# A change to a kernel

A Trainium2 kernel in raw Bass. Each change is traced through the code before it is run; then its result is given, and at the end why.

## The inputs

The reference program's inputs, by name, type and shape:

~~~text
x: float32 [8, 256, 256]
ctx_2048: float32 [8, 64, 256]
mask_Bx1xSxS2_ff0: float32 [8, 1, 256, 64]
mask_BxS2_ik0: int32 [8, 64]
L0_xattn_Wq: float32 [256, 256]
L0_xattn_bq: float32 [256]
L0_xattn_Wk: float32 [256, 64]
L0_xattn_bk: float32 [64]
L0_xattn_Wv: float32 [256, 64]
L0_xattn_bv: float32 [64]
L0_xattn_Wo: float32 [256, 256]
L0_xattn_bo: float32 [256]
L0_xattn_gamma: float32 [256]
L0_xattn_beta: float32 [256]
L1_xattn_q_w: float32 [256, 256]
L1_xattn_q_b: float32 [256]
L1_xattn_kv_w: float32 [256, 512]
L1_xattn_kv_b: float32 [512]
L1_xattn_out_w: float32 [256, 256]
L1_xattn_out_b: float32 [256]
L1_xattn_postnorm_w: float32 [256]
L1_xattn_mlp_w1: float32 [256, 1024]
L1_xattn_mlp_b1: float32 [1024]
L1_xattn_mlp_w2: float32 [1024, 256]
L1_xattn_mlp_b2: float32 [256]
L2_xattn_w_q: float32 [256, 256]
L2_xattn_w_k: float32 [256, 256]
L2_xattn_w_v: float32 [256, 256]
L2_xattn_w_o: float32 [256, 256]
L2_xattn_alpha: float32 []
L3_xattn_ln1_scale: float32 [256]
L3_xattn_ln1_offset: float32 [256]
L3_xattn_wq1: float32 [256, 2048]
L3_xattn_bq1: float32 [2048]
L3_xattn_wk1: float32 [256, 2048]
L3_xattn_bk1: float32 [2048]
L3_xattn_wv1: float32 [256, 2048]
L3_xattn_bv1: float32 [2048]
L3_xattn_wo1: float32 [2048, 256]
L3_xattn_bo1: float32 [256]
L3_xattn_bias_k1: float32 [1, 1, 16, 128]
L3_xattn_bias_v1: float32 [1, 1, 16, 128]
L3_xattn_ln2_scale: float32 [256]
L3_xattn_ln2_offset: float32 [256]
L3_xattn_wq2: float32 [256, 2048]
L3_xattn_bq2: float32 [2048]
L3_xattn_wk2: float32 [256, 2048]
L3_xattn_bk2: float32 [2048]
L3_xattn_wv2: float32 [256, 2048]
L3_xattn_bv2: float32 [2048]
L3_xattn_wo2: float32 [2048, 256]
L3_xattn_bo2: float32 [256]
L3_xattn_bias_k2: float32 [1, 1, 16, 128]
L3_xattn_bias_v2: float32 [1, 1, 16, 128]
L3_xattn_ln_mlp_scale: float32 [256]
L3_xattn_ln_mlp_offset: float32 [256]
L3_xattn_w_fc1: float32 [256, 1024]
L3_xattn_b_fc1: float32 [1024]
L3_xattn_w_fc2: float32 [1024, 256]
L3_xattn_b_fc2: float32 [256]
~~~

## The kernel

This version passes the check below. Parts that the changes do not touch are left out, as marked.

~~~python
from contextlib import ExitStack
import numpy as np
import concourse.bass as bass
from concourse import mybir
F32 = mybir.dt.float32
I32 = mybir.dt.int32
F32R = mybir.dt.float32r
BF16 = mybir.dt.bfloat16
ALU = mybir.AluOpType
ACT = mybir.ActivationFunctionType
X = mybir.AxisListType.X
PARTS = ((0, 0), (0, 1), (1, 0))
# ... lines 13 to 18 left out
P = 128
D = 256
KT = D // P
B = 8
S = 256
SC = 64
QT_B = S // P
NQ = B * QT_B
T = B * S
C = B * SC
HALF = P // 2
H0, G0, D0 = 32, 8, 8
SCALE0 = float(1.0 / np.sqrt(np.float32(D0)))
EPS0 = 1e-6
H1, D1 = 16, 16
QUADS, PIECES, UNITS = H1 // 4, 5, 2 * H1
# ... lines 35 to 42 left out
QC = CH // P
# ... lines 44 to 58 left out
W0 = dict(wq=(0, 512), wk=(512, 512), wo=(1024, 512), wv=(1536, 128))
# ... lines 60 to 65 left out
        self.sem, self.steps, self.per, self.k = sem(name), list(steps), len(steps), 0
        assert len(set(self.steps)) == self.per, name
    def now(self, i, step):
        return (i + 1) * self.per + (self.steps.index(step) + 1)
# ... lines 70 to 79 left out
        self.sem, self.per, self.seed = sem(name), per, per + 1
        owned.append(self)
    def at(self, i, k=0):
# ... lines 83 to 87 left out
        self.sem, self.per, self.seed = earlier.sem, per, earlier.end(iterations)
# ... lines 89 to 93 left out
def build(nc, io, out):
    ctx = ExitStack()
    with ctx:
# ... lines 97 to 100 left out
        ps = ctx.enter_context(nc.psum_tensor("ps", [P, 8, 512], F32))
# ... lines 102 to 107 left out
        ident = cst[:, 0:P]
        def const(name, k=0):
            return cst[:, CONST[name][0] + k:CONST[name][0] + k + 1]
        def pvec(name, kt):
            c = VECS.index(name) * KT + kt
            return vec[:, c:c + 1]
# ... lines 114 to 116 left out
        def prow(name):
            k = ROWS.index(name)
            return row1[:, k, :] if k < len(ROWS) - 3 else row3[:, k - (len(ROWS) - 3), :]
        def wt(tile, cols, name):
            a, n = cols[name]
            return tile[:, a:a + n].rearrange("p (k n) -> p k n", k=KT)
        upto2 = ExitStack()
        row1 = sb("row1", [P, len(ROWS) - 3, D], where=upto2)
        early = ExitStack()
        xT = sb("xT", [P, KT, T], where=early)
# ... lines 127 to 132 left out
        w0 = sb("w0", [P, 1664], where=l0)
# ... lines 134 to 138 left out
        qp0 = [sb(f"qp0_{n}", [P, KT, S], F32R, where=l0) for n in ("high", "low")]
        kp0 = [sb(f"kp0_{n}", [P, KT, 4 * SC], F32R, where=l0) for n in ("high", "low")]
        p0 = [sb(f"p0_{u}", [P, 1024], where=l0) for u in range(4)]
        mx0 = [sb(f"mx0_{u}", [P, H0 // 2], where=l0) for u in range(4)]
        pT0 = [sb(f"pT0_{t}", [P, 8, P], where=l0) for t in range(2)]
        oT0 = [sb(f"oT0_{t}", [P, 2 * P], where=l0) for t in range(2)]
        ri0 = sb("ri0", [P, H0], where=l0)
        ao0 = sb("ao0", [P, D], where=l0)
        aoT0 = sb("aoT0", [P, KT, P], where=l0)
        xb0 = [sb(f"xb0_{t}", [P, D], where=l0) for t in range(2)]
        y0 = sb("y0", [P, D], where=l0)
        st0 = sb("st0", [P, 6], where=l0)
        mv0 = [sb(f"mv0_{t}", [P, 4], where=l0) for t in range(2)]
        xn0 = [sb(f"xn0_{t}", [P, D], where=l0) for t in range(2)]
        xg0 = sb("xg0", [P, D], where=l0)
# ... lines 154 to 169 left out
        t1 = {n: sb(f"{n}1", [P, KT, S], where=l1) for n in "qk"}
        pt1 = {n: [sb(f"{n}p1_{t}", [P, 3, KT, S], BF16, where=l1) for t in range(2)] for n in "qk"}
        oz1 = sb("oz1", [3 * H1, KEYS1], BF16, where=l1)
        l1p = ExitStack()
        tc1 = sb("tc1", [P, KT, C], where=l1p)
        pc1 = sb("pc1", [P, 3, KT, C], BF16, where=l1p)
# ... lines 176 to 183 left out
            part = lambda name, shape: [sb(f"{name}{m}_{c}", shape, F32R, where=where) for c in ("high", "low")]
# ... lines 185 to 224 left out
        cp3 = [sb(f"cp3_{n}", [P, KT, C], F32R, where=prep) for n in ("high", "low")]
        wh3 = [sb(f"wh3_{t}", [P, SPLIT], F32R, where=prep) for t in range(2)]
        wl3 = [sb(f"wl3_{t}", [P, SPLIT], F32R, where=prep) for t in range(2)]
        kh = [sb(f"kh_{n}", [P, C], F32R, where=prep) for n in ("high", "low")]
        vh = [sb(f"vh_{n}", [P, C], F32R, where=prep) for n in ("high", "low")]
# ... lines 230 to 258 left out
        pdv = Steps(sem, "prep_dve", ["ones", "k0", "v0", "m1", "v1"])
# ... lines 260 to 265 left out
        E0 = tallies("l0_pe", own_pe, q=1, scores=4, turned_a=4, turned_b=4, values=4, heads=4, heads_turned=2, projected=2, normed_turned=2)
        A0 = tallies("l0_act", own_act, q_high=1, heads_out=4, weights=4, high=4, heads_turned=2, normed_turned=2)
        D0t = tallies("l0_dve", own_dve, q_low=1, masked=4, maxima=4, inverse=2, heads=2, sums=2, stats=2,
                      mean=2, eps=2, normed=2)
        G0s = tallies("l0_pool", own_pool, k_high=1, k_low=1, shifted=4, root=2, scaled=2, rows=2, bias=2)
        E1 = tallies("l1_pe", own_pe, k_ctx=1, q=1, k=1, v=1, scores=UNITS, max_turned=1, pieces=QUADS * PIECES, heads=QUADS,
                     heads_back=2, heads_turned=1, projected=1, normed_turned=1)
        A1 = tallies("l1_act", own_act, q=1, k=1, q_high=1, k_high=1, v=1, max_high=1, weights=QUADS * PIECES, heads=QUADS,
                     heads_turned=1, normed_turned=1, k_ctx=1, k_ctx_high=1)
        D1t = tallies("l1_dve", own_dve, maxima=UNITS, max_low=1, inverse=2, heads=2, sums=1, squares=2,
                      mean=1, normed=1)
        G1 = tallies("l1_pool", own_pool, k_ctx_rest=1, k_ctx_mid=1, k_ctx_low=1, rows=2, values_zero=2, values_ones=2, q_rest=1, k_rest=1, q_mid=1, k_mid=1, q_low=1, k_low=1, values=1,
# ... lines 278 to 288 left out
        DM = [mlp_counts(D1t, B, h_low=("maxima", FT), wa_low=("inverse", 4), wb_high=("squares", 4), x_high=("sums", 1),
                         stats=("heads", QC), mean=("mean", QC), eps=("normed", QC), normed=("max_low", QC))]
        DM[0].update(mlp_counts(G1, B, first=("k_ctx_rest", QC), rows=("k_ctx_mid", QC)))
        GM = [mlp_counts(G1, B, x_low=("q_low", 1), wb_low=("k_low", 4), root=("root", QC), xb=("bias", QC))]
        for of, steps in ((EM, dict(up=FT, down=QC, turned=QC)), (AM, dict(gelu=FT, h_high=FT, xc=QC, wa_high=4)),
                          (DM, dict(h_low=FT, wa_low=4, wb_high=4, x_high=1, stats=QC, mean=QC, eps=QC, normed=QC, first=QC, rows=QC)),
                          (GM, dict(x_low=1, wb_low=4, root=QC, xb=QC))):
# ... lines 296 to 298 left out
        E2 = mlp_counts(E1, B, keys=("q", 1), keys_q=("k", 1), values=("v", 1), values_out=("max_turned", 2), turned=("pieces", 1),
                        scores=("heads_turned", 1), weights_turned=("projected", 1), out=("normed_turned", 1))
# ... lines 301 to 312 left out
        E3 = tallies("attn_pe", own_pe, normed=2, scores=2, turned_a=2, turned_b=2, turned_bias=2, out=2)
# ... lines 314 to 320 left out
        def feed(a, i, k):
            s = 2 * i + k - FEED
            if not a or s < 0:
                return []
            out = [("N", s), ("A", s)] if s < QC else []
            out += [("T", s - 1), ("a", s - 1)] if 1 <= s <= QC else []
            out += [("X", 0)] if s == QC else []
            out += [("x", 0)] if s == QC + 1 else []
            out += [("C", s - QC), ("c", s - QC)] if QC <= s < QC + 4 else []
            return out
        def settle(eng):
            eng.nop(nofuse=True)
        q_parts = nc.dram_tensor("q_parts", (B, 3 * KT, P, S), BF16, kind="Internal").ap()
        bias_rows = nc.dram_tensor("bias_rows", (2, H3, BIAS_ROWS, C), BF16, kind="Internal").ap()
        k_parts = nc.dram_tensor("k_parts", (B, 3 * KT, P, KEYS1), BF16, kind="Internal").ap()
# ... lines 336 to 347 stand in the diff
                "T P U P U t V P U P U W P U h J w j P U P U P U P U P U U V M h m r").split()
        assert [SLOT.count(x) for x in "UPVh"] == [UNITS, QUADS * PIECES, QUADS, QUADS]
        OF_BATCH = dict(U=1, P=0, Q=3, K=3, W=1, T=-1, J=-1, N=-2, M=1, q=3, k=3, w=1, t=-1, j=-1, n=-2, m=1, r=-1,
                        B0=-1, B1=-1, b0=-1, b1=-1)
        EARLY = 2
        SLOTS = range(EARLY - 3, B + 2)
        def slot(n):
            out = []
            for at, step in enumerate(SLOT):
                k = SLOT[:at].count(step)
                if step in "Vh":
                    quad = QUADS * n + k - 1
# ... lines 360 to 389 left out
            def wait(t, i, k=0):
                sp.wait_ge(t.sem, t.at(i, k))
                settle(sp)
# ... lines 393 to 478 left out
        def _(pe):
            mm, tr = nc.tensor.matmul, nc.tensor.transpose
# ... lines 481 to 497 left out
            last.then_inc(ppe.sem, ppe.did("v0"))
            pe.wait_ge(dma_k, 32)
            pe.wait_ge(dma_xT0, 16)
            def wait(t, i, k=0):
                pe.wait_ge(t.sem, t.at(i, k))
            def keys_ctx1():
                pe.wait_ge(dma_w1, 16)
                for mt in range(KT):
                    for kt in range(KT):
                        last = mm(ps[:, 4 + mt, :], wt(w1, W1, "wk")[:, kt, mt * P:(mt + 1) * P], cT[:, kt, :],
                                  start=kt == 0, stop=kt == KT - 1)
                last.then_inc(E1["k_ctx"].sem, 1)
            def queries0(i):
                for mt in range(KT):
                    for kt in range(KT):
                        last = mm(ps[:, 7, mt * S:(mt + 1) * S], wt(w0, W0, "wq")[:, kt, mt * P:(mt + 1) * P],
                                  xT[:, kt, bass.ds(i * S, S)], start=kt == 0, stop=kt == KT - 1)
                last.then_inc(E0["q"].sem, 1)
            def scores0(i, u):
# ... lines 517 to 526 left out
                last.then_inc(E0["scores"].sem, 1)
            def turn0(i, u):
                wait(A0["weights"], i, u)
                wait(A0["high"], i, u - 1)
                for half, name in ((0, "a"), (1, "b")):
                    if half:
                        wait(A0["heads_out"], i, u - 1)
                    for n in range(4):
                        blk = 4 * half + n
                        last = tr(ps[:, 4 + half, n * P:(n + 1) * P], p0[u][:, blk * P:(blk + 1) * P], ident)
                    last.then_inc(E0[f"turned_{name}"].sem, 1)
            def values0(i, u):
                wait(A0["high"], i, u)
                for c in range(2):
                    for j in range(4):
                        blk = 8 * (u % 2) + 4 * c + j
                        g = 4 * ((blk // 2) % 2) + blk // 4
                        last = mm(ps[32 * j:32 * j + 32, 5, c * P:(c + 1) * P],
                                  vbd[:, i * G0 + g, :, :].rearrange("p h d -> p (h d)"), pT0[u % 2][:, 4 * c + j, :], start=True, stop=True)
                last.then_inc(E0["values"].sem, 1)
            def heads0(i, k):
                wait(A0["heads_out"], i, k)
                if k % 2 == 0:
                    wait(D0t["heads"], i, k // 2 - 1)
# ... lines 551 to 588 stand in the diff
                        x = xT[:, kt, i * S:(i + 1) * S]
                        lhs, rhs = ((x[:, half * P:(half + 1) * P], wt(w1, W1, "wv")[:, kt, :]) if name == "v" else
                                    (wt(w1, W1, "w" + name)[:, kt, half * P:(half + 1) * P], x))
                        last = mm(ps[:, bank, half * S:(half + 1) * S], lhs, rhs, start=kt == 0, stop=kt == KT - 1)
                last.then_inc(E1[name].sem, 1)
            def early1(i):
                wait(D0t["masked"], B - 1, 2 + i)
                project1(i, "q", 2 * i)
                project1(i, "k", 2 * i + 1)
            def values_ctx1():
                wait(A1["q"], EARLY - 1)
                wait(A1["k"], EARLY - 1)
                for b in range(B):
                    for hf in range(2):
                        for kt in range(KT):
                            last = mm(ps[HALF * hf:HALF * (hf + 1), b // 2, (b % 2) * D:(b % 2 + 1) * D],
# ... lines 605 to 631 stand in the diff
                    pe.wait_ge(dma_rows, 9 * 16)
                    wait(G1["mask"], i)
                wait(D1t["maxima"], i, u - 2)
                if i == 0 and u < 2:
                    pe.wait_ge(pdv.sem, pdv.now(0, "v1"))
                h, t = u // 2, u % 2
                mm(ps[:, u % 2, 0:KEYS1], qs1[i % 3][0:MASK_ROW + 1, h, t * P:(t + 1) * P], ks1[i % 3][0:MASK_ROW + 1, h, :],
                   start=True, stop=True).then_inc(E1["scores"].sem, 1)
            def piece1(i, p):
                g, r = p // PIECES, p % PIECES
                if p == 0:
                    pe.wait_ge(dma_max, 64 * (i + 1))
                    if i == 0:
                        pe.wait_ge(pdv.sem, pdv.now(0, "v1"))
                wait(A1["weights"], i, p - 3)
# ... lines 647 to 669 left out
                last.then_inc(E1["heads"].sem, 1)
# ... lines 671 to 686 left out
                last.then_inc(E1["projected"].sem, 1)
# ... lines 688 to 752 left out
                last.then_inc(EM[1]["turned"].sem, 1)
# ... lines 754 to 801 left out
                    last.then_inc(E2["turned"].sem, 1)
# ... lines 803 to 808 left out
                    last.then_inc(E2["scores"].sem, 1)
# ... lines 810 to 818 left out
            def mlp_down(m, w, i, first):
# ... lines 820 to 822 left out
                for f in range(FT):
# ... lines 824 to 831 left out
                    for t in tiles:
                        high, low = (h[:, f, t * P:(t + 1) * P] for h in w["h"])
# ... lines 834 to 842 left out
                            pe.wait_ge(D3t["rows"].sem, attn_end(D3t["rows"], 1))
# ... lines 844 to 848 left out
            pe.wait_ge(A1["normed_turned"].sem, A1["normed_turned"].end(B))
            pe.wait_ge(D1t["normed"].sem, D1t["normed"].end(B))
# ... lines 851 to 876 left out
                last.then_inc(EH["scores"].sem, 1)
# ... lines 878 to 901 left out
                last.then_inc(EH["bias"].sem, 1)
# ... lines 903 to 920 left out
            def attend(a):
                def wait(t, i, k):
                    pe.wait_ge(t.sem, t.at(i, k + a * B * t.per))
# ... lines 924 to 930 left out
                    last.then_inc(E3["normed"].sem, 1)
                def scores(i, k, first=False):
# ... lines 933 to 950 left out
                    last.then_inc(E3["scores"].sem, 1)
                def turn(i, k):
# ... lines 953 to 1002 left out
                    pe.wait_ge(D3t["rows"].sem, attn_end(D3t["rows"], 0))
# ... lines 1004 to 1011 left out
            pe.wait_ge(D3t["shifted_bias"].sem, attn_end(D3t["shifted_bias"], 1))
            mlp_products(1, m3)
        @block.scalar
        def _(act):
            def copy(o, x, bias=0.0, scale=1.0):
                return nc.scalar.activation(o, x, ACT.Identity, bias=bias, scale=scale)
            def exp(o, x, bias=0.0, scale=1.0):
                return nc.scalar.activation(o, x, ACT.Exp, bias=bias, scale=scale)
            for s in own_act:
                act.sem_inc(s.sem, s.seed)
            def wait(t, i, k=0):
                act.wait_ge(t.sem, t.at(i, k))
# ... lines 1024 to 1042 stand in the diff
            def own1(i, kind, bank):
                wait(E1[kind], i)
                if i:
                    wait(G1[f"{kind}_low"], i - 1)
                for mt in range(KT):
                    last = copy(t1[kind][:, mt, :], ps[:, bank, mt * S:(mt + 1) * S], bias=pvec(f"L1_b{kind}", mt))
                last.then_inc(A1[kind].sem, 1)
                wait(A1[kind], i)
                if i >= 2:
                    act.wait_ge(dma_part[i % 2], 32 * (i // 2))
                copy(pt1[kind][i % 2][:, 0, :, :], t1[kind][:, :, :]).then_inc(A1[f"{kind}_high"].sem, 1)
# ... lines 1054 to 1102 stand in the diff
                wait(E1["pieces"], i, p)
                if quad >= 2:
                    wait(E1["heads"], i, g - 2)
                exp(pT1[quad % 2][r][:, :], ps[:, 2 + (QUADS * PIECES * i + p) % 3, :], scale=SCALE1).then_inc(A1["weights"].sem, 1)
            def heads1(i, g):
                wait(E1["heads"], i, g)
                if i and g == 0:
                    wait(E1["heads_back"], i - 1, 1)
                copy(oT1[:, g, :], ps[:, 5, 0:S]).then_inc(A1["heads"].sem, 1)
            def columns1(step, i, bank, o, **scaled):
                wait(E1[step], i)
                for kt in range(KT):
                    last = copy(o(kt), ps[:, bank, kt * S:(kt + 1) * S], **{name: pvec(v, kt) for name, v in scaled.items()})
                last.then_inc(A1[step].sem, 1)
            def values1(i):
                wait(E1["v"], i)
                if i >= 2:
                    wait(E1["heads"], i - 2, QUADS - 1)
                if i == 0:
                    wait(G1["values_ones"], 0, 1)
                copy(vt1[i % 2][:, 0:2, :, 0:D1], ps[:, 7, :].rearrange("p (t h d) -> p t h d", t=QT_B, h=H1)
                     ).then_inc(A1["v"].sem, 1)
# ... lines 1125 to 1158 left out
            def move2(move, k):
                if move in "kv":
                    step = "keys" if move == "k" else "values"
# ... lines 1162 to 1178 left out
                         ).then_inc(A2["turned"].sem, 1)
# ... lines 1180 to 1211 left out
            act.wait_ge(E1["normed_turned"].sem, E1["normed_turned"].end(B))
            act.wait_ge(D1t["normed"].sem, D1t["normed"].end(B))
# ... lines 1214 to 1230 left out
                last.then_inc(AH["scores"].sem, 1)
# ... lines 1232 to 1262 left out
                def wait(t, i, k):
                    act.wait_ge(t.sem, t.at(i, k + a * B * t.per))
# ... lines 1265 to 1270 left out
                    last.then_inc(A3["normed"].sem, 1)
# ... lines 1272 to 1295 left out
                                act.wait_ge(E3["scores"].sem, E3["scores"].at(B + 3, 1))
# ... lines 1297 to 1314 left out
                    act.wait_ge(D3t["rows"].sem, attn_end(D3t["rows"], 0))
# ... lines 1316 to 1323 left out
        def _(dve):
# ... lines 1325 to 1329 left out
            def step(s, i, name, ins):
# ... lines 1331 to 1340 left out
            def values0():
                dve.wait_ge(ppe.sem, ppe.now(0, "v0"))
                dve.wait_ge(ppo.sem, ppo.now(0, "zeros"))
                for hf in range(2):
                    v.tensor_scalar(vbd[:, :, hf, 0:D0], ps[:, 6, :].rearrange("p (g d) -> p g d", d=D0),
                                    const("half", hf), None, ALU.mult)
                    last = v.tensor_scalar(vbd[:, :, hf, D0:D0 + 1], ones[:, 0:B * G0].unsqueeze(2), const("half", hf), None, ALU.mult)
                last.then_inc(pdv.sem, pdv.did("v0"))
            def mask_row0():
                v.tensor_scalar(mask1[:, :], maski[:, :], 0.0, MASKED, ALU.is_equal, ALU.mult).then_inc(pdv.sem, pdv.did("m1"))
            def values_ctx1():
                dve.wait_ge(ppe.sem, ppe.now(0, "v1"))
                for e in range(2):
                    heads = vc1[:, :, :, :].rearrange("p b (g e r) d -> p (b g) e r d", e=2, r=2)[:, :, e]
                    v.tensor_scalar(heads[:, :, :, D1:D1 + 1],
                                    const("half", e).unsqueeze(2).unsqueeze(3).broadcast_to([P, B * H1 // 4, 2, 1]),
                                    1.0, None, ALU.mult)
                    last = v.tensor_scalar(heads[:, :, :, 0:D1],
                                           ps[:, 0:4, :].rearrange("p k (g e r d) -> p (k g) e r d", e=2, r=2, d=D1)[:, :, e],
                                           const("half", e), None, ALU.mult)
                last.then_inc(pdv.sem, pdv.did("v1"))
            def wait(t, i, k=0):
                dve.wait_ge(t.sem, t.at(i, k))
            def own(t, i, k, ins):
                ins.then_inc(t.sem, 1)
                dve.wait_ge(t.sem, t.at(i, k))
            def queries0(i):
                wait(A0["q_high"], i)
                for mt in range(KT):
                    last = v.scalar_tensor_tensor(qp0[1][:, mt, :], ps[:, 7, mt * S:(mt + 1) * S], pvec("L0_bq", mt),
                                                  qp0[0][:, mt, :].bitcast(F32), ALU.add, ALU.subtract)
                last.then_inc(D0t["q_low"].sem, 1)
            def maxima0(i, u):
                t, hf = u // 2, u % 2
                wait(E0["scores"], i, u)
                wait(E0["turned_b"], i, u - 4)
                p = p0[u][:, :].rearrange("p (h k) -> p h k", k=SC)
                own(D0t["masked"], i, u, v.tensor_tensor(
# ... lines 1379 to 1434 stand in the diff
                if u == 0 and i >= 2:
                    wait(E1["max_turned"], i - 2)
                v.tensor_reduce(nm1[i % 2][:, t, h:h + 1], ps[:, u % 2, 0:KEYS1], X, ALU.max, negate=True
                                ).then_inc(D1t["maxima"].sem, 1)
            def heads_out1(i, t):
                wait(E1["heads_back"], i, t)
                av = ps[:, 6 + t, :].rearrange("p (h d) -> p h d", h=H1)
                own(D1t["inverse"], i, t, v.reciprocal(ri1[:, t, :].unsqueeze(2), av[:, :, D1:D1 + 1]))
                if i:
                    wait(E1["heads_turned"], i - 1)
                v.tensor_tensor(ao1[:, t, :].rearrange("p (h d) -> p h d", h=H1), av[:, :, 0:D1],
                                ri1[:, t, :].unsqueeze(2).broadcast_to([P, H1, D1]), ALU.mult).then_inc(D1t["heads"].sem, 1)
            def residual1(i):
                wait(E1["projected"], i)
                wait(G1["bias"], i)
                own(D1t["sums"], i, 0, v.tensor_tensor(y1[:, :, :], ps[:, 6, :].rearrange("p (t n) -> p t n", t=QT_B), xb1[:, :, :],
                                                       ALU.add))
# ... lines 1452 to 1454 left out
                v.tensor_scalar(ms1[:, 1, :], ms1[:, 0, :], 1.0 / D, EPS1, ALU.mult, ALU.add).then_inc(D1t["mean"].sem, 1)
# ... lines 1456 to 1461 left out
                last.then_inc(D1t["normed"].sem, 1)
# ... lines 1463 to 1487 left out
                v.tensor_scalar(mv[:, 2:3], mv[:, 1:2], EPS3, None, ALU.add).then_inc(DM[1]["eps"].sem, 1)
# ... lines 1489 to 1491 left out
                                ).then_inc(DM[1]["normed"].sem, 1)
# ... lines 1493 to 1509 left out
                    v.reciprocal(sm[:, 2:3], sm[:, 1:2]).then_inc(D2["inverse"].sem, 1)
# ... lines 1511 to 1513 left out
                    v.scalar_tensor_tensor(xr[:, k, :], ps[:, 1, 0:D], sm[:, 2:3], xr[:, k, :], ALU.mult, ALU.add).then_inc(D2["rows"].sem, 1)
# ... lines 1515 to 1546 left out
                        own(DM[m]["first"], i, t, v.tensor_tensor(rows, ps[:, 2 + t, 0:D], w["xb"][t % 2][:, :], ALU.add))
                        v.tensor_tensor(rows, ps[:, 2 + t, D:2 * D], rows, ALU.add).then_inc(DM[m]["rows"].sem, 1)
# ... lines 1549 to 1613 left out
            def attend(a):
                def wait(t, i, k):
                    dve.wait_ge(t.sem, t.at(i, k + a * B * t.per))
# ... lines 1617 to 1621 left out
                def stats(i, k):
# ... lines 1623 to 1627 left out
                    v.tensor_scalar(mv[:, 2:3], mv[:, 1:2], EPS3, None, ALU.add).then_inc(D3t["eps"].sem, 1)
# ... lines 1629 to 1633 left out
                                    ).then_inc(D3t["normed"].sem, 1)
# ... lines 1635 to 1645 left out
                def inverse(i, k):
# ... lines 1647 to 1656 left out
                    v.tensor_tensor(rows(i, k), ps[:, 7, 0:D], xb3[k % 2][:, :], ALU.add).then_inc(D3t["rows"].sem, 1)
# ... lines 1658 to 1678 left out
                def early():
# ... lines 1680 to 1708 left out
        def _(pool):
# ... lines 1710 to 1716 left out
            def root(dst, src):
                return g.tensor_tensor(dst, src, const("minus_half"), ALU.pow)
            def xq(i, t):
                return xr[:, bass.ds(2 * i + t, 1), :].rearrange("p o n -> p (o n)")
            def wait(t, i, k=0):
                pool.wait_ge(t.sem, t.at(i, k))
            def alone1(t, i, k, ins):
                ins.then_inc(t.sem, 1)
                wait(t, i, k)
                settle(pool)
            def parts1(i, kind):
                x, parts = t1[kind][:, :, :], pt1[kind][i % 2]
                wait(A1[f"{kind}_high"], i)
                alone1(G1[f"{kind}_rest"], i, 0, g.tensor_tensor(x, x, parts[:, 0, :, :], ALU.subtract))
                alone1(G1[f"{kind}_mid"], i, 0, g.tensor_copy(parts[:, 1, :, :], x))
                g.tensor_tensor(parts[:, 2, :, :], x, parts[:, 1, :, :], ALU.subtract).then_inc(G1[f"{kind}_low"].sem, 1)
            def keys0(i):
                wait(E0["scores"], i, -1)
                settle(pool)
                k = kbd[:, :, bass.ds(i, 1), :].rearrange("p k o n -> p k (o n)")
                g.tensor_copy(kp0[0][:, :, :], k).then_inc(G0s["k_high"].sem, 1)
                wait(G0s["k_high"], i)
                settle(pool)
                g.tensor_tensor(kp0[1][:, :, :], k, kp0[0][:, :, :].bitcast(F32), ALU.subtract).then_inc(G0s["k_low"].sem, 1)
            def shift0(i, u):
# ... lines 1742 to 1807 stand in the diff
                else:
                    pool.wait_ge(pdv.sem, pdv.now(0, "v1"))
                g.tensor_copy(vt1[i % 2][:, 2, :, 0:D1 + 1], vc1[:, i, :, :]).then_inc(G1["values"].sem, 1)
            def mask_row1(i, *own_work):
                if i >= 3:
                    wait(E1["pieces"], i - 3, QUADS * PIECES - 1)
                wait(*own_work)
                settle(pool)
                alone1(G1["mask"], i, 0, g.tensor_copy(
                    ks1[i % 3][MASK_ROW:MASK_ROW + 1, :, S:KEYS1],
                    mask1[MASK_ROW:MASK_ROW + 1, i * SC:(i + 1) * SC].unsqueeze(1).broadcast_to([1, H1, SC])))
            def bias1(i):
                if i:
                    wait(D1t["sums"], i - 1)
                g.tensor_tensor(xb1[:, :, :], xr[:, QT_B * i:QT_B * (i + 1), :], prow("L1_bo").unsqueeze(1).broadcast_to([P, QT_B, D]),
                                ALU.add).then_inc(G1["bias"].sem, 1)
            def root1(i):
                wait(D1t["mean"], i)
                g.tensor_tensor(ms1[:, 2, :], ms1[:, 1, :], const("minus_half").broadcast_to([P, QT_B]), ALU.pow
                                ).then_inc(G1["root"].sem, 1)
# ... lines 1828 to 1850 left out
                root(mvm[t % 2][:, 3:4], mvm[t % 2][:, 2:3]).then_inc(GM[1]["root"].sem, 1)
            def mlp_input_low(m, w, i):
                wait(DM[m]["x_high"], i)
                high, low = w["x"][i % 2]
# ... lines 1855 to 1875 left out
            pool.wait_ge(E1["normed_turned"].sem, E1["normed_turned"].end(B))
            pool.wait_ge(D1t["normed"].sem, D1t["normed"].end(B))
            pool.wait_ge(A1["normed_turned"].sem, A1["normed_turned"].end(B))
# ... lines 1879 to 1884 left out
            def attend(a):
                def wait(t, i, k):
                    pool.wait_ge(t.sem, t.at(i, k + a * B * t.per))
                def root3(i, k):
                    wait(D3t["eps"], i, k)
                    root(mv3[k % 2][:, 3:4], mv3[k % 2][:, 2:3]).then_inc(G3["root"].sem, 1)
# ... lines 1891 to 1896 left out
                def bias(i, k):
                    wait(D3t["rows"], i, k - 2)
                    settle(pool)
                    g.tensor_tensor(xb3[k % 2][:, :], xq(i, k), prow(f"bo{a + 1}"), ALU.add).then_inc(G3["bias"].sem, 1)
# ... lines 1901 to 1933 left out
                    pool.wait_ge(DM[0]["rows"].sem, DM[0]["rows"].end(NCH))
# ... lines 1935 to 1938 left out
                    pool.wait_ge(D3t["rows"].sem, attn_end(D3t["rows"], 0))
# ... lines 1940 to 1948 left out
def kernel(**inputs):
# ... lines 1950 to 1975 left out
    def heads(n):
# ... lines 1977 to 2013 left out
~~~

## The check

Each version is built for the chip and then run in the instruction-level simulator with its race detector on. The run must end, and the outputs must be finite and agree with the reference within bounds. A version can fail by a data race, a semaphore race, a deadlock, NaN or inf, wrong values, a read of memory that it has not written, or a refusal by the build. The simulator fills memory that was never written with NaN and refuses most reads of bytes that still belong to an earlier tile.

## Change 1, to the kernel above

~~~diff
--- before.py
+++ after.py
@@ -336,12 +336,14 @@
         x_rows = io["x"].rearrange("b (t p) d -> p (b t) d", p=P)
         out_rows = out.rearrange("b (t p) d -> p (b t) d", p=P)
         block = ctx.enter_context(nc.Block())
-        def tail0(slot, first, after):
-            if slot % 2 == 0:
-                of = dict(sums=slot // 2 - 2, heads=slot // 2 - 1)
-            else:
-                of = dict(turned=slot // 2 - 2, projected=slot // 2 - 1)
-            return {step: k for step, k in of.items() if not (first and k < 0) and not (after and k >= 0)}
+        PER_UNIT, PER_TILE = "STVBCOEM", "HPNYXRG"
+        def steps0(order):
+            for turn in range(-3, B + 3):
+                for word in order.split():
+                    step, per = word[0], 4 if word[0] in PER_UNIT else 2 if word[0] in PER_TILE else 1
+                    n = int(word[1:]) + per * turn
+                    if 0 <= n < per * B:
+                        yield step, n // per, n % per
         def context_place(h):
             return (h // 2) % 2, h % 2
         SLOT = ("U U V U U Q U h U q U K U U k N U n P U P U P U P U P U B0 B1 b0 U P U P U V P U P U b1 P U h "
@@ -551,38 +553,26 @@
                 for c in range(2):
                     last = tr(ps[:, 6, (2 * (k % 2) + c) * P:(2 * (k % 2) + c + 1) * P], oT0[k % 2][:, c * P:(c + 1) * P], ident)
                 last.then_inc(E0["heads"].sem, 1)
-            def turn_rows0(t, i, k, rows, ready, before):
-                wait(ready, i, k)
-                if before:
-                    wait(before, i, k - 1)
+            def normed_turned0(i, c):
+                wait(D0t["normed"], i, c)
+                if c == 0 and i and i + 1 < B:
+                    wait(D0t["q_low"], i + 1)
                 for kt in range(KT):
-                    last = tr(ps[:, 7, kt * P:(kt + 1) * P], rows[:, kt * P:(kt + 1) * P], ident)
-                last.then_inc(t.sem, 1)
-            def slot0(i, u, first=False, final=False, after=False):
-                k = tail0(u, first, after)
-                if not after:
-                    turn0(i, u)
-                if not (first and u == 0) and not (after and u):
-                    heads0(i, u - 1)
-                if "turned" in k:
-                    if u == 1 and not (final or after):
-                        wait(D0t["q_low"], i + 1)
-                    turn_rows0(E0["normed_turned"], i, k["turned"], xn0[k["turned"] % 2], D0t["normed"], None)
-                if "projected" in k:
-                    turn_rows0(E0["heads_turned"], i, k["projected"], ao0, D0t["heads"], A0["normed_turned"])
-                if not after and not (final and u >= 1):
-                    scores0(i + (u >= 1), (u + 3) % 4)
-                if not after:
-                    values0(i, u)
-                if "projected" in k:
-                    wait(A0["heads_turned"], i, k["projected"])
-                    for kt in range(KT):
-                        last = mm(ps[:, 7, 0:D], aoT0[:, kt, :], wt(w0, W0, "wo")[:, kt, :], start=kt == 0, stop=kt == KT - 1)
-                    last.then_inc(E0["projected"].sem, 1)
-                if u == 0 and not (final or after):
-                    if not first:
-                        wait(D0t["sums"], i, -2)
-                    queries0(i + 1)
+                    last = tr(ps[:, 7, kt * P:(kt + 1) * P], xn0[c][:, kt * P:(kt + 1) * P], ident)
+                last.then_inc(E0["normed_turned"].sem, 1)
+            def heads_turned0(i, c):
+                wait(D0t["heads"], i, c)
+                wait(A0["normed_turned"], i, c - 1)
+                if i == 0 and c < 2:
+                    wait(D0t["q_low"], 1)
+                for kt in range(KT):
+                    last = tr(ps[:, 7, kt * P:(kt + 1) * P], ao0[:, kt * P:(kt + 1) * P], ident)
+                last.then_inc(E0["heads_turned"].sem, 1)
+            def projected0(i, c):
+                wait(A0["heads_turned"], i, c)
+                for kt in range(KT):
+                    last = mm(ps[:, 7, 0:D], aoT0[:, kt, :], wt(w0, W0, "wo")[:, kt, :], start=kt == 0, stop=kt == KT - 1)
+                last.then_inc(E0["projected"].sem, 1)
             def project1(i, name, bank):
                 for half in range(2):
                     for kt in range(KT):
@@ -605,27 +595,37 @@
                                       cT[:, kt, b * SC:(b + 1) * SC], wt(w1, W1, "wv")[:, kt, :],
                                       start=kt == 0, stop=kt == KT - 1)
                 last.then_inc(ppe.sem, ppe.did("v1"))
-            queries0(0)
-            keys_ctx1()
-            scores0(0, 0)
-            scores0(0, 1)
-            scores0(0, 2)
-            pe.wait_ge(dma_xT, 16)
-            wait(A1["k_ctx"], 0)
-            pe.wait_ge(pdv.sem, pdv.now(0, "v0"))
-            for u in range(4):
-                slot0(0, u, first=True)
-            for i in range(1, B - 1):
-                for u in range(4):
-                    slot0(i, u)
-            for u in range(4):
-                slot0(B - 1, u, final=True)
-                if 1 <= u < 1 + EARLY:
-                    early1(u - 1)
-            for u in range(4):
-                slot0(B, u, after=True)
-                if u == 1:
-                    values_ctx1()
+            for step, i, k in steps0("T1 N-2 S4 V1 H-1 S5 P-1 B0 B1 T2 S6 V2 N-1 T3 H0 S7 V3 P0 T4 Q2 B2 V4 B3"):
+                if step == "Q":
+                    if i == 1:
+                        wait(D0t["q_low"], 0)
+                        pe.wait_ge(dma_xT, 16)
+                    elif i:
+                        wait(D0t["sums"], i - 2, 0)
+                    queries0(i)
+                    if i == 0:
+                        keys_ctx1()
+                elif step == "S":
+                    scores0(i, k)
+                elif step == "T":
+                    if i == k == 0:
+                        wait(A1["k_ctx"], 0)
+                        pe.wait_ge(pdv.sem, pdv.now(0, "v0"))
+                    turn0(i, k)
+                elif step == "V":
+                    values0(i, k)
+                    if i == B - 1 and 1 <= k < 1 + EARLY:
+                        early1(k - 1)
+                    elif i == B - 1 and k == 1 + EARLY:
+                        values_ctx1()
+                elif step == "B":
+                    heads0(i, k)
+                elif step == "H":
+                    heads_turned0(i, k)
+                elif step == "P":
+                    projected0(i, k)
+                elif step == "N":
+                    normed_turned0(i, k)
             def unit1(i, u):
                 if u == 0:
                     pe.wait_ge(dma_stack[i % 3], STACK_DMAS * 16 * (i // 3 + 1))
@@ -1024,19 +1024,17 @@
             act.dma_start(mask0[:, :, :], io["mask0"].rearrange("b o (t p) k -> p (b o t) k", p=P)).then_inc(dma_m, 16)
             act.dma_start(maski[:, :], io["mask1"].partition_broadcast(P)).then_inc(dma_m, 16)
             act.wait_ge(dma_k, 32)
-            wait(E0["q"], 0)
-            for mt in range(KT):
-                last = copy(qp0[0][:, mt, :], ps[:, 7, mt * S:(mt + 1) * S], bias=pvec("L0_bq", mt))
-            last.then_inc(A0["q_high"].sem, 1)
-            act.wait_ge(dma_xT, 16)
-            wait(E1["k_ctx"], 0)
-            for mt in range(KT):
-                last = copy(tc1[:, mt, :], ps[:, 4 + mt, :], bias=pvec("L1_bk", mt))
-            last.then_inc(A1["k_ctx"].sem, 1)
-            wait(A1["k_ctx"], 0)
-            copy(pc1[:, 0, :, :], tc1[:, :, :]).then_inc(A1["k_ctx_high"].sem, 1)
+            def keys_ctx1():
+                act.wait_ge(dma_xT, 16)
+                wait(E1["k_ctx"], 0)
+                for mt in range(KT):
+                    last = copy(tc1[:, mt, :], ps[:, 4 + mt, :], bias=pvec("L1_bk", mt))
+                last.then_inc(A1["k_ctx"].sem, 1)
+                wait(A1["k_ctx"], 0)
+                copy(pc1[:, 0, :, :], tc1[:, :, :]).then_inc(A1["k_ctx_high"].sem, 1)
             def queries0(i):
                 wait(E0["q"], i)
+                wait(E0["scores"], i, -1)
                 for mt in range(KT):
                     last = copy(qp0[0][:, mt, :], ps[:, 7, mt * S:(mt + 1) * S], bias=pvec("L0_bq", mt))
                 last.then_inc(A0["q_high"].sem, 1)
@@ -1054,49 +1052,46 @@
             def weights0(i, u):
                 wait(G0s["shifted"], i, u)
                 exp(p0[u][:, :], p0[u][:, :]).then_inc(A0["weights"].sem, 1)
-            def slot0(i, u, first=False, final=False, after=False):
-                k = tail0(u, first, after)
-                if not after:
-                    wait(E0["values"], i, u - 2)
-                    for half, name in ((0, "a"), (1, "b")):
-                        wait(E0[f"turned_{name}"], i, u)
-                        last = copy(pT0[u % 2][:, 4 * half:4 * half + 4, :], ps[:, 4 + half, :].rearrange("p (k n) -> p k n", k=4))
-                    last.then_inc(A0["high"].sem, 1)
-                if "turned" in k:
-                    c = k["turned"]
-                    wait(E0["normed_turned"], i, c)
-                    for kt in range(KT):
-                        last = copy(xT[:, kt, bass.ds(i * S + c * P, P)], ps[:, 7, kt * P:(kt + 1) * P],
-                                    pvec("L0_beta", kt), pvec("L0_gamma", kt))
-                    last.then_inc(A0["normed_turned"].sem, 1)
-                if "projected" in k:
-                    c = k["projected"]
-                    wait(E0["heads_turned"], i, c)
-                    wait(E0["projected"], i, c - 1)
-                    for kt in range(KT):
-                        last = copy(aoT0[:, kt, :], ps[:, 7, kt * P:(kt + 1) * P], bias=pvec("L0_bv", kt))
-                    last.then_inc(A0["heads_turned"].sem, 1)
-                if not after and not (final and u == 3):
-                    weights0(i + (u == 3), (u + 1) % 4)
-                if not after:
-                    wait(E0["values"], i, u)
-                    wait(E0["heads"], i, u - 2)
-                    copy(oT0[u % 2][:, :], ps[:, 5, 0:2 * P]).then_inc(A0["heads_out"].sem, 1)
-                if u == 0 and not (final or after):
-                    queries0(i + 1)
-            weights0(0, 0)
-            for u in range(4):
-                slot0(0, u, first=True)
-            for i in range(1, B - 1):
-                for u in range(4):
-                    slot0(i, u)
-            for u in range(4):
-                slot0(B - 1, u, final=True)
-                if 1 <= u < 1 + EARLY:
-                    own1(u - 1, "q", 2 * u - 2)
-                    own1(u - 1, "k", 2 * u - 1)
-            for u in range(4):
-                slot0(B, u, after=True)
+            def turned0(i, u):
+                wait(E0["values"], i, u - 2)
+                for half, name in ((0, "a"), (1, "b")):
+                    wait(E0[f"turned_{name}"], i, u)
+                    last = copy(pT0[u % 2][:, 4 * half:4 * half + 4, :], ps[:, 4 + half, :].rearrange("p (k n) -> p k n", k=4))
+                last.then_inc(A0["high"].sem, 1)
+            def heads_out0(i, u):
+                wait(E0["values"], i, u)
+                wait(E0["heads"], i, u - 2)
+                copy(oT0[u % 2][:, :], ps[:, 5, 0:2 * P]).then_inc(A0["heads_out"].sem, 1)
+            def normed_columns0(i, c):
+                wait(E0["normed_turned"], i, c)
+                for kt in range(KT):
+                    last = copy(xT[:, kt, bass.ds(i * S + c * P, P)], ps[:, 7, kt * P:(kt + 1) * P],
+                                pvec("L0_beta", kt), pvec("L0_gamma", kt))
+                last.then_inc(A0["normed_turned"].sem, 1)
+            def heads_columns0(i, c):
+                wait(E0["heads_turned"], i, c)
+                wait(E0["projected"], i, c - 1)
+                for kt in range(KT):
+                    last = copy(aoT0[:, kt, :], ps[:, 7, kt * P:(kt + 1) * P], bias=pvec("L0_bv", kt))
+                last.then_inc(A0["heads_turned"].sem, 1)
+            for step, i, k in steps0("Q1 O0 C1 N-2 H-1 O1 E2 C2 E3 O2 N-1 C3 H0 E4 O3 E5 C4"):
+                if step == "Q":
+                    queries0(i)
+                    if i == 0:
+                        keys_ctx1()
+                elif step == "C":
+                    turned0(i, k)
+                elif step == "E":
+                    weights0(i, k)
+                elif step == "O":
+                    heads_out0(i, k)
+                    if i == B - 1 and 1 <= k < 1 + EARLY:
+                        own1(k - 1, "q", 2 * k - 2)
+                        own1(k - 1, "k", 2 * k - 1)
+                elif step == "N":
+                    normed_columns0(i, k)
+                elif step == "H":
+                    heads_columns0(i, k)
             def weights1(i, p):
                 g, r = p // PIECES, p % PIECES
                 quad = QUADS * i + g
@@ -1379,56 +1374,48 @@
                     p, ps[:, 2 * hf:2 * hf + 2, :].rearrange("p j (h k) -> p (j h) k", k=SC),
                     mask0[:, bass.ds(2 * i + t, 1), :].broadcast_to([P, H0 // 2, SC]), ALU.add))
                 v.tensor_reduce(mx0[u][:, :], p, X, ALU.max).then_inc(D0t["maxima"].sem, 1)
-            def slot0(i, u, first=False, final=False, after=False):
-                k = tail0(u, first, after)
-                if not after and not (final and u >= 2):
-                    maxima0(i + (u >= 2), (u + 2) % 4)
-                if "sums" in k:
-                    c = k["sums"]
-                    t = c % 2
-                    wait(E0["projected"], i, c)
-                    wait(G0s["bias"], i, c)
-                    own(D0t["sums"], i, c, v.tensor_tensor(y0[:, :], ps[:, 7, 0:D], xb0[t][:, :], ALU.add))
-                    own(D0t["stats"], i, c, v.bn_stats(st0[:, :], y0[:, :]))
-                    settle(dve)
-                    own(D0t["mean"], i, c, v.bn_aggr(mv0[t][:, 0:2], st0[:, :]))
-                    v.tensor_scalar(mv0[t][:, 2:3], mv0[t][:, 1:2], EPS0, None, ALU.add).then_inc(D0t["eps"].sem, 1)
-                if "sums" in k:
-                    wait(G0s["root"], i, c)
-                    wait(E0["normed_turned"], i, c - 2)
-                    wait(G0s["scaled"], i, c - 2)
-                    v.tensor_scalar(xn0[t][:, :], y0[:, :], mv0[t][:, 0:1], mv0[t][:, 3:4], ALU.subtract, ALU.mult
-                                    ).then_inc(D0t["normed"].sem, 1)
-                if "heads" in k:
-                    c = k["heads"]
-                    wait(E0["heads"], i, 2 * c + 1)
-                    av = ps[:, 6, :].rearrange("p (h d) -> p h d", d=2 * D0)
-                    own(D0t["inverse"], i, c, v.reciprocal(ri0[:, :].unsqueeze(2), av[:, :, D0:D0 + 1]))
-                    wait(E0["heads_turned"], i, c - 1)
-                    for kt in range(KT):
-                        last = v.tensor_tensor(
-                            ao0[:, kt * P:(kt + 1) * P].rearrange("p (j h d) -> p j h d", j=4, h=4),
-                            av[:, :, 0:D0].rearrange("p (j k h) d -> p j k h d", j=4, k=2)[:, :, kt],
-                            ri0[:, :].rearrange("p (j k h) -> p j k h", j=4, k=2)[:, :, kt].unsqueeze(3).broadcast_to([P, 4, 4, D0]),
-                            ALU.mult)
-                    last.then_inc(D0t["heads"].sem, 1)
-                if u == 0 and not (final or after):
-                    queries0(i + 1)
-            queries0(0)
-            values0()
-            dve.wait_ge(dma_m, 32)
-            maxima0(0, 0)
-            maxima0(0, 1)
-            mask_row0()
-            for u in range(4):
-                slot0(0, u, first=True)
-            for i in range(1, B - 1):
-                for u in range(4):
-                    slot0(i, u)
-            for u in range(4):
-                slot0(B - 1, u, final=True)
-            for u in range(4):
-                slot0(B, u, after=True)
+            def sums0(i, c):
+                wait(E0["projected"], i, c)
+                wait(G0s["bias"], i, c)
+                own(D0t["sums"], i, c, v.tensor_tensor(y0[:, :], ps[:, 7, 0:D], xb0[c][:, :], ALU.add))
+                own(D0t["stats"], i, c, v.bn_stats(st0[:, :], y0[:, :]))
+                settle(dve)
+                own(D0t["mean"], i, c, v.bn_aggr(mv0[c][:, 0:2], st0[:, :]))
+                v.tensor_scalar(mv0[c][:, 2:3], mv0[c][:, 1:2], EPS0, None, ALU.add).then_inc(D0t["eps"].sem, 1)
+            def normed0(i, c):
+                wait(G0s["root"], i, c)
+                wait(E0["normed_turned"], i, c - 2)
+                wait(G0s["scaled"], i, c - 2)
+                v.tensor_scalar(xn0[c][:, :], y0[:, :], mv0[c][:, 0:1], mv0[c][:, 3:4], ALU.subtract, ALU.mult
+                                ).then_inc(D0t["normed"].sem, 1)
+            def heads0(i, c):
+                wait(E0["heads"], i, 2 * c + 1)
+                av = ps[:, 6, :].rearrange("p (h d) -> p h d", d=2 * D0)
+                own(D0t["inverse"], i, c, v.reciprocal(ri0[:, :].unsqueeze(2), av[:, :, D0:D0 + 1]))
+                wait(E0["heads_turned"], i, c - 1)
+                for kt in range(KT):
+                    last = v.tensor_tensor(
+                        ao0[:, kt * P:(kt + 1) * P].rearrange("p (j h d) -> p j h d", j=4, h=4),
+                        av[:, :, 0:D0].rearrange("p (j k h) d -> p j k h d", j=4, k=2)[:, :, kt],
+                        ri0[:, :].rearrange("p (j k h) -> p j k h", j=4, k=2)[:, :, kt].unsqueeze(3).broadcast_to([P, 4, 4, D0]),
+                        ALU.mult)
+                last.then_inc(D0t["heads"].sem, 1)
+            for step, i, k in steps0("N-2 Q1 H-1 M4 Y-1 H0 N-1 M5 M6 Y0 M7"):
+                if step == "Q":
+                    queries0(i)
+                    if i == 0:
+                        values0()
+                        dve.wait_ge(dma_m, 32)
+                elif step == "M":
+                    maxima0(i, k)
+                    if i == 0 and k == 3:
+                        mask_row0()
+                elif step == "H":
+                    heads0(i, k)
+                elif step == "Y":
+                    sums0(i, k)
+                elif step == "N":
+                    normed0(i, k)
             def maxima1(i, u):
                 h, t = u // 2, u % 2
                 wait(E1["scores"], i, u)
@@ -1742,66 +1729,59 @@
                 wait(D0t["maxima"], i, u)
                 p = p0[u][:, :].rearrange("p (h k) -> p h k", k=SC)
                 g.tensor_tensor(p, p, mx0[u][:, :].unsqueeze(2).broadcast_to([P, H0 // 2, SC]), ALU.subtract).then_inc(G0s["shifted"].sem, 1)
-            def slot0(i, u, first=False, final=False, after=False):
-                k = tail0(u, first, after)
-                if u == 1 and not (final or after):
-                    keys0(i + 1)
-                if not after and not (final and u >= 2):
-                    shift0(i + (u >= 2), (u + 2) % 4)
-                if "sums" in k:
-                    c = k["sums"]
-                    wait(D0t["eps"], i, c)
-                    root(mv0[c % 2][:, 3:4], mv0[c % 2][:, 2:3]).then_inc(G0s["root"].sem, 1)
-                if "turned" in k:
-                    c = k["turned"]
-                    wait(D0t["normed"], i, c)
-                    wait(G0s["rows"], i, c - 1)
-                    g.tensor_tensor(xg0[:, :], xn0[c % 2][:, :], prow("L0_gamma"), ALU.mult).then_inc(G0s["scaled"].sem, 1)
-                    wait(G0s["scaled"], i, c)
-                    settle(pool)
-                    g.tensor_tensor(xq(i, c), xg0[:, :], prow("L0_beta"), ALU.add).then_inc(G0s["rows"].sem, 1)
-                if "projected" in k:
-                    c = k["projected"]
-                    wait(D0t["sums"], i, c - 2)
-                    settle(pool)
-                    g.tensor_tensor(xb0[c % 2][:, :], xq(i, c), prow("L0_bo"), ALU.add).then_inc(G0s["bias"].sem, 1)
+            def keys_ctx1():
+                wait(A1["k_ctx_high"], 0)
+                g.tensor_tensor(tc1[:, :, :], tc1[:, :, :], pc1[:, 0, :, :], ALU.subtract).then_inc(G1["k_ctx_rest"].sem, 1)
+                wait(G1["k_ctx_rest"], 0)
+                settle(pool)
+                g.tensor_copy(pc1[:, 1, :, :], tc1[:, :, :]).then_inc(G1["k_ctx_mid"].sem, 1)
+                wait(G1["k_ctx_mid"], 0)
+                settle(pool)
+                g.tensor_tensor(pc1[:, 2, :, :], tc1[:, :, :], pc1[:, 1, :, :], ALU.subtract).then_inc(G1["k_ctx_low"].sem, 1)
+            def rows0(i, c):
+                wait(D0t["normed"], i, c)
+                wait(G0s["rows"], i, c - 1)
+                g.tensor_tensor(xg0[:, :], xn0[c][:, :], prow("L0_gamma"), ALU.mult).then_inc(G0s["scaled"].sem, 1)
+                wait(G0s["scaled"], i, c)
+                settle(pool)
+                g.tensor_tensor(xq(i, c), xg0[:, :], prow("L0_beta"), ALU.add).then_inc(G0s["rows"].sem, 1)
+            def bias0(i, c):
+                wait(D0t["sums"], i, c - 2)
+                settle(pool)
+                g.tensor_tensor(xb0[c][:, :], xq(i, c), prow("L0_bo"), ALU.add).then_inc(G0s["bias"].sem, 1)
+            def root0(i, c):
+                wait(D0t["eps"], i, c)
+                root(mv0[c][:, 3:4], mv0[c][:, 2:3]).then_inc(G0s["root"].sem, 1)
             pool.wait_ge(pdv.sem, pdv.now(0, "k0"))
-            keys0(0)
-            wait(A1["k_ctx_high"], 0)
-            g.tensor_tensor(tc1[:, :, :], tc1[:, :, :], pc1[:, 0, :, :], ALU.subtract).then_inc(G1["k_ctx_rest"].sem, 1)
-            wait(G1["k_ctx_rest"], 0)
-            settle(pool)
-            g.tensor_copy(pc1[:, 1, :, :], tc1[:, :, :]).then_inc(G1["k_ctx_mid"].sem, 1)
-            wait(G1["k_ctx_mid"], 0)
-            settle(pool)
-            g.tensor_tensor(pc1[:, 2, :, :], tc1[:, :, :], pc1[:, 1, :, :], ALU.subtract).then_inc(G1["k_ctx_low"].sem, 1)
-            shift0(0, 0)
-            shift0(0, 1)
-            pool.wait_ge(dma_x, 16)
-            pool.wait_ge(dma_rowv, 48)
-            for u in range(4):
-                slot0(0, u, first=True)
-            for i in range(1, B - 1):
-                for u in range(4):
-                    slot0(i, u)
-            for u in range(4):
-                slot0(B - 1, u, final=True)
-                if u == 0:
-                    settle(pool)
-                    alone1(G1["rows"], 0, 0, g.memset(oz1[0:2 * H1, :], 1.0))
-                    alone1(G1["rows"], 0, 1, g.memset(oz1[2 * H1:3 * H1, :], 0.0))
-                if u == 2:
-                    settle(pool)
-                    parts1(0, "q")
-                    settle(pool)
-                    parts1(0, "k")
-            for u in range(4):
-                slot0(B, u, after=True)
-                if u == 1:
-                    settle(pool)
-                    parts1(1, "q")
-                    settle(pool)
-                    parts1(1, "k")
+            for step, i, k in steps0("R-2 G-4 K1 M2 X0 G-3 M3 R-1 M4 M5 X1"):
+                if step == "K":
+                    keys0(i)
+                    if i == 0:
+                        keys_ctx1()
+                elif step == "M":
+                    shift0(i, k)
+                    if i == 0 and k == 1:
+                        pool.wait_ge(dma_x, 16)
+                        pool.wait_ge(dma_rowv, 48)
+                    if i == B - 1 and k == 2:
+                        settle(pool)
+                        alone1(G1["rows"], 0, 0, g.memset(oz1[0:2 * H1, :], 1.0))
+                        alone1(G1["rows"], 0, 1, g.memset(oz1[2 * H1:3 * H1, :], 0.0))
+                    if i == B - 1 and k == 3:
+                        settle(pool)
+                        parts1(0, "q")
+                elif step == "R":
+                    root0(i, k)
+                    if i == B - 1:
+                        settle(pool)
+                        parts1(k, "qk"[1 - k])
+                        settle(pool)
+                    if i == B - 1 and k == 1:
+                        parts1(1, "k")
+                elif step == "G":
+                    rows0(i, k)
+                elif step == "X":
+                    bias0(i, k)
             def values1(i):
                 if i >= 2:
                     wait(E1["heads"], i - 2, QUADS - 1)
~~~

### Trace

1. Hunks in order.
 - Shared: `tail0` is replaced by the generator `steps0`. "STVBCOEM" count 4 per batch, "HPNYXRG" 2, and Q and K 1.
 - TensorE: `turn_rows0` and `slot0` become `normed_turned0`, `heads_turned0` and `projected0`, all on bank 7, with changed `q_low` waits. The driver loop is replaced.
 - ScalarE: `slot0` is split up. `queries0` gains `wait(E0["scores"], i, -1)`. Buffers `pT0`, `oT0`, `xT`, `aoT0`, banks 4, 5 and 7.
 - VectorE: `slot0` is split into `sums0`, `normed0` and `heads0`. Buffers `y0`, `mv0`, `xn0`, `ao0`, banks 6 and 7.
 - GpSimd: `slot0` is split into `rows0`, `bias0` and `root0`. `parts1` is moved into the R steps. Buffers `xg0`, `xb0`, `xr`, `tc1`, `pc1`.

2. Expansion of the orders; numbers are flat, n = per*i + k.
 - TensorE: turn -2 gives Q0. Turn -1 gives S0 S1 S2 S3 T0 Q1 V0. Turn 0 gives T1 S4 V1 S5 B0 B1 T2 S6 V2 T3 H0 S7 V3 P0 T4 Q2 B2 V4 B3. Turn 1 gives T5 N0 S8 V5 H1 S9 P1 ... T8 Q3 B6 V8 B7.
 - ScalarE: turn -1 gives Q0 E0 E1 C0. Turn 0 gives Q1 O0 C1 O1 E2 C2 E3 O2 C3 H0 E4 O3 E5 C4. Turn 1 starts Q2 O4 C5 N0 H1.
 - VectorE: turn -1 gives Q0 M0 M1 M2 M3. Turn 0 gives Q1 M4 H0 M5 M6 Y0 M7. Turn 1 starts N0 Q2 H1 M8 Y1 H2 N1.
 - GpSimd: turn -1 gives K0 M0 M1. Turn 0 gives K1 M2 X0 M3 M4 M5 X1. Turn 1 starts R0 K2 M6 X2 M7 R1.

3. Does the start-up hang? T0 needs E0, which needs shift M0, maxima M0 and S0. None of these needs T0. S3 comes before T0, and the printed maxima wait `wait(E0["turned_b"], i, u - 4)` is met by the seed there. ScalarE's Q1 needs S3 and the TensorE Q1, both issued before V0. O0 then needs V0. This closes with no cycle. The body of `scores0` is left out, so its waits are not counted on.

4. Does turn 0 hang?
 - T1 needs O0, E1 and C0, all earlier in the ScalarE order than C1.
 - B1 needs O1, which needs V1, already issued.
 - H0 needs the VectorE H0, which needs B1.
 - P0 needs the ScalarE H0.
 - Q2 executes `wait(D0t["sums"], i - 2, 0)`, that is Y0. Y0 needs P0 and X0, both issued earlier.
 - T4 needs E4 and O3, with O3 after V3.
 - V4 needs C4, whose shift M4 has no dependence on V4.

 The printed dependencies let TensorE reach turn 1.

5. Bank 7 in turn 0. Q1 is written in turn -1, and H0 is the next writer. `heads_turned0` has `if i == 0 and c < 2:` and `wait(D0t["q_low"], 1)`. VectorE's `queries0(1)`, the last reader of Q1, is therefore complete. It had itself waited on `A0["q_high"]`, so the ScalarE read is complete too. H0 is safe. P0 follows the ScalarE copy through `wait(A0["heads_turned"], i, c)`, and Q2 follows Y0. Turn 0 closes on bank 7.

6. Bank 7 at the change of turn. Q2 fills `ps[:, 7, mt * S:(mt + 1) * S]` for mt 0 and 1, which is all 512 columns. Two engines read it: ScalarE into `qp0[0]`, and VectorE through `v.scalar_tensor_tensor(qp0[1][:, mt, :], ps[:, 7, mt * S:(mt + 1) * S], ...)`, which increments `q_low`. The next TensorE writer of the bank is N0, i = 0 and c = 0, with `tr(ps[:, 7, kt * P:(kt + 1) * P], xn0[c]...)` over columns 0 to 255. Does N0 wait for both readers?

7. The ScalarE reader: T5 comes just before N0 and holds `wait(A0["heads_out"], i, u - 1)`, that is O4. ScalarE issues Q2 before O4, and the Trainium skill calls that engine's queue strict FIFO. This path orders the ScalarE read before N0.

8. The VectorE reader: N0 executes `wait(D0t["normed"], i, c)` for (0, 0). The second wait stands under `if c == 0 and i and i + 1 < B:`, and i is 0, so it is skipped. On VectorE the turn-1 order is N0 and then Q2. The increment of `normed` that releases TensorE is thus posted by the instruction in front of `queries0(2)`. It says nothing about the read of bank 7 that follows.

9. Could another wait cover it? Between Q2 and N0 TensorE runs B2, V4, B3 and T5.
 - B2 waits on O2 and the VectorE H0 of turn 0.
 - V4 waits on C4.
 - B3 waits on O3.
 - T5 waits on E5, C4 and O4.

 None of these ScalarE steps waits on `q_low` 2. The latest VectorE event TensorE has learned of is `normed` 0, which precedes the read. S8 may wait for `q_low` 2 in its omitted lines, but it comes after N0 in program order and cannot help. The two accesses are unordered.

10. A middle trip: in turn 2 the TensorE step N2 is (1, 0). It follows Q3 of turn 1 and waits for `q_low` at i + 1 = 2, while the bank holds query 3. VectorE again runs N2 before `queries0(3)`. The index is one batch too small. The removed code, in slot (i, 1), turned tile i - 1 and waited for `q_low` of i + 1, which is two past the tile's own batch. In the new function i already names the tile's batch, so the matching index would be i + 2. The fault recurs each turn while a later query exists.

11. Effect: TensorE writes bank 7 over the same partitions and columns that VectorE reads. The Trainium skill's PSUM page says the hardware neither arbitrates nor stalls such an overlap and raises a collision. If the write wins, `qp0[1]` would hold transposed rows minus the high part, so values could go wrong as well, but only downstream of the unordered pair.

12. Remaining places, briefly.
 - `y0`: N0 precedes Y1 on VectorE with the `own` wait of H1 on `inverse` between them, which covers N0's read, and `own` waits for each sums instruction. `mv0[c]` for root R0 is gated by `eps`. These close.
 - `xn0[0]` is rewritten by N2 after `wait(E0["normed_turned"], i, c - 2)` and the matching `scaled` wait. This closes.
 - `xb0`: X2 waits on Y0, its last reader. This closes.
 - `qp0[0]` is rewritten by the ScalarE Q2 only after `wait(E0["scores"], i, -1)`, that is S7. This closes.
 - GpSimd at the tail: R14 is followed by `parts1(0, "k")`, and R15 by `parts1(1, "q")` and `parts1(1, "k")`. With `parts1(0, "q")` after M31, the order q, k, q, k is kept.

13. Ranking: the missing order between VectorE's `queries0(2)` read and TensorE's N0 write of bank 7 comes first, in turn 1. It follows from program order and the skipped wait, whatever the timing. No printed cycle stops the run before it. The forecast is a data race on PSUM bank 7, reported by the race detector before any comparison of outputs.

Verdict before the run: it fails with a data race (chance of passing: 5 in 100).

### Result

The version failed with a data race.

~~~text
PsumBankConflict: PSUM bank conflict (core 0): PE WRITE(ps) and the earlier DVE READ(ps) both use PSUM bank 7, partitions 0-31, and nothing orders them: the earlier instruction is DVE instruction #44 and engine PE is only synchronized with DVE instructions through #42.
Prior Instruction I-11313 : DVE TensorScalarPtr out=[dt.float32r@qp0_low_set+256:[[512, 128], [1, 256]]] in=[dt.float32@ps_set+3840:[[4096, 128], [1, 256]], dt.float32@vec_set+1:[[46, 128], [1, 1]], dt.float32@qp0_high_set+256:[[512, 128], [1, 256]]] op0=AluOpType.add reverse0=False op1=AluOpType.subtract reverse1=False apply_transpose=False is_tensor_scalar_addr=False is_scalar_tensor_tensor=True is_tensor_tensor_scan=False negate_second_output=False  update:S[l0_dve_q_low]++1
Current Instruction I-882 :  PE Matmult wait:S[l0_dve_normed]>=4 out=[dt.float32@ps_set+3584:[[4096, 128], [1, 128]]] in=[dt.float32@cst_set:[[145, 128], [1, 128]], dt.float32@xn0_0_set:[[256, 128], [1, 128]]] start_tensor_calc=True stop_tensor_calc=True is_transpose=True tile_size=(128, 128) tile_position=(0, 0) 
~~~

## Trying a fix

Steps 8 and 10 found it: I-882 is N0 (`l0_dve_normed`>=4), I-11313 is `queries0(2)` on bank 7, DVE #44 against #42. N0 needs `q_low` of `i + 2`. Separately, `parts1(0, "k")` after R14 closes a cycle through ScalarE's `own1(1, "k", 3)`; it must follow M31.

~~~diff
--- before.py
+++ after.py
@@ -556,6 +556,6 @@
             def normed_turned0(i, c):
                 wait(D0t["normed"], i, c)
-                if c == 0 and i and i + 1 < B:
-                    wait(D0t["q_low"], i + 1)
+                if c == 0 and i + 2 < B:
+                    wait(D0t["q_low"], i + 2)
                 for kt in range(KT):
                     last = tr(ps[:, 7, kt * P:(kt + 1) * P], xn0[c][:, kt * P:(kt + 1) * P], ident)
@@ -1771,12 +1771,12 @@
                         settle(pool)
                         parts1(0, "q")
+                        settle(pool)
+                        parts1(0, "k")
                 elif step == "R":
                     root0(i, k)
                     if i == B - 1:
                         settle(pool)
-                        parts1(k, "qk"[1 - k])
+                        parts1(1, "qk"[k])
                         settle(pool)
-                    if i == B - 1 and k == 1:
-                        parts1(1, "k")
                 elif step == "G":
                     rows0(i, k)
~~~

VectorE's Q2 needs only `q_high` and earlier work, so N0's wait closes the race without a cycle. Unmoved, `parts1(0, "k")` would wait for R14, hence Y14, P14 and ScalarE H14; H14 follows `own1(1, "k", 3)`, which waits for `k_low` 0. After M31 it needs only `own1(0, "k", 1)`. The order q, k, q, k stays. No count or space changes; left-out score waits and the handover to layer 1 remain the risk. Chance of passing: 82 in 100.

The patched version passed the check.

The run confirms that the two edits together pass the check, and the patched version was not run on a chip. It does not prove the `parts1` hunk alone, since the wait cycle was found by reading. The `q_low` wait cures the race; N0 gives up its overlap with the VectorE read. GpSimd now does both layer-1 splits of batch 0 before R13. Ordering VectorE as "Q1 N-2" would be another place to mend; that order was not run.

## Why change 1 failed

TensorE may overwrite a PSUM bank only after the last read of what lies there, and a wait for an increment posted before that read does not cover the read. Before the change, `slot0` at u = 1 waited for `q_low` of `i + 1`, where i was the slot's batch and the turned tile belonged to `i - 1`. In `normed_turned0` i is the tile's own batch, so the same query is `i + 2`.

The second rule: an engine must not be made to wait for work that depends on what stands later in its own order. Before the change, `parts1(0, "k")` came directly after `parts1(0, "q")` in slot (B - 1, 2), ahead of that batch's first root. By the printed code the change breaks this, but the failing run stopped before it.

A chip is exposed to the race too: the PSUM page says overlapping accesses to one bank and quadrant are not arbitrated, raise `PSUM_COLLISION` and can return wrong data.

The trace in hindsight. The forecast was right. Steps 6 to 9 decided it, and the message confirms their pair of accesses. Step 3's doubt about the left-out body of `scores0` did not matter for this turn, and step 9's caveat on S8 is harmless, since S8 follows N0. Step 10's index `i + 2` is the one that the patched version uses, and that version ran through the later trips and passed. Step 1 says that `parts1` is moved into the R steps, but `parts1(0, "q")` hangs on M31, as step 12 has it. Step 12's look at the GpSimd tail checks only the order q, k, q, k and misses the wait cycle through `parts1(0, "k")`.

To carry over. When a loop is re-ordered into a software pipeline and a helper's batch index changes meaning, recompute for the first and a middle trip which batch last filled the shared PSUM bank, and check that the next writer waits on the reader's own increment, or on one that is ordered after the read, not on one posted just before it. Trace the last trip as well, where extra work is hung on the steps, for a wait that leads back to a later step of the same engine.
